# A change to a kernel

A Trainium2 kernel in raw Bass. Each change is traced through the code before it is run; then its result is given, and at the end why.

## The inputs

From the reference program:

~~~python
kernel_name = 'mk_seq_postln_d1_jaxref_r8_49c361'
_drawn_inputs = setup_inputs
def setup_inputs(seed: int=0):
    np.random.seed(seed)
    _w = jnp.asarray
    def _L0_attn_setup():
        import jax, jax.numpy as jnp
        import numpy as np
        N_HEAD = 16
        N_EMBED = 256
        N_BLOCK = 256
        THETA = 10000.0
        def _rope_cos_sin(n_head, head_dim):
            freqs = THETA ** (-(jnp.arange(0, head_dim, 2, dtype=jnp.float32) / head_dim))
            t = jnp.arange(n_head, dtype=jnp.float32)
            ang = jnp.outer(t, freqs)
            return (jnp.cos(ang)[None, :, None, :], jnp.sin(ang)[None, :, None, :])
        def _apply_rope(x, cos, sin):
            B, H, T, hd = x.shape
            xp = x.reshape(B, H, T, hd // 2, 2)
            a, b = (xp[..., 0], xp[..., 1])
            out = jnp.stack([a * cos - b * sin, a * sin + b * cos], axis=-1)
            return out.reshape(B, H, T, hd)
        key = jax.random.key(seed)
        ks = jax.random.split(key, 5)
        E = N_EMBED
        x = jax.random.normal(ks[0], (2, 256, E), dtype=jnp.float32)
        s = 1.0 / np.sqrt(E)
        w_attn = jax.random.normal(ks[1], (E, 3 * E), dtype=jnp.float32) * s
        b_attn = jnp.zeros((3 * E,), dtype=jnp.float32)
        w_proj = jax.random.normal(ks[2], (E, E), dtype=jnp.float32) * s
        b_proj = jnp.zeros((E,), dtype=jnp.float32)
        return {'x': x, 'w_attn': w_attn, 'b_attn': b_attn, 'w_proj': w_proj, 'b_proj': b_proj}
    _L0_attn_in = _L0_attn_setup()
    def _L0_ffn_setup():
        import jax, jax.numpy as jnp
        import numpy as np
        D_MODEL = 256
        FFN = 512
        N_EXPERTS = 8
        TOP_K = 2
        key = jax.random.key(seed)
        k1, k2, k3, k4 = jax.random.split(key, 4)
        scale = 0.02
        hidden_states = jax.random.normal(k1, (4, 128, D_MODEL), dtype=jnp.float32)
        router_w = jax.random.normal(k2, (N_EXPERTS, D_MODEL), dtype=jnp.float32) * scale
        ws = jax.random.normal(k3, (N_EXPERTS, 2 * FFN, D_MODEL), dtype=jnp.float32) * scale
        w2s = jax.random.normal(k4, (N_EXPERTS, D_MODEL, FFN), dtype=jnp.float32) * scale
        return {'hidden_states': hidden_states, 'router_w': router_w, 'ws': ws, 'w2s': w2s}
    _L0_ffn_in = _L0_ffn_setup()
    _d = {'L0_attn_x': _L0_attn_in['x'], 'L0_attn_w_attn': _L0_attn_in['w_attn'], 'L0_attn_b_attn': _L0_attn_in['b_attn'], 'L0_attn_w_proj': _L0_attn_in['w_proj'], 'L0_attn_b_proj': _L0_attn_in['b_proj'], 'L0_ffn_router_w': _L0_ffn_in['router_w'], 'L0_ffn_ws': _L0_ffn_in['ws'], 'L0_ffn_w2s': _L0_ffn_in['w2s']}
    _x0 = _d['L0_attn_x']
    _d['L0_attn_x'] = jax.random.normal(jax.random.fold_in(jax.random.key(seed), 1), (4, 512, 256), dtype=_x0.dtype)
    del _x0
    return _d
def setup_inputs(seed=0):
    import zlib
    import numpy as np
    out = dict(_drawn_inputs(seed))
    spreads = {'L0_attn_b_attn': (0.0, 0.751), 'L0_attn_b_proj': (0.0, 0.1)}
    factors = {'L0_ffn_router_w': 3.812, 'L0_ffn_ws': 3.319, 'L0_ffn_w2s': 3.322}
    for name, (base, spread) in spreads.items():
        noise = np.random.default_rng([zlib.crc32(name.encode()), seed]).standard_normal(out[name].shape)
        drawn = base * np.exp(spread * noise) if base else spread * noise
        out[name] = jnp.asarray(drawn.astype(out[name].dtype))
    for name, factor in factors.items():
        out[name] = (out[name] * factor).astype(out[name].dtype)
    return out
~~~

## The kernel

This version passes the check below. Parts that the changes do not touch are left out, as marked.

~~~python
import concourse.bass as bass
from concourse import mybir
from contextlib import ExitStack
import numpy as np
F32 = mybir.dt.float32
BF16 = mybir.dt.bfloat16
F16 = mybir.dt.float16
I32 = mybir.dt.int32
U32 = mybir.dt.uint32
ALU = mybir.AluOpType
ACT = mybir.ActivationFunctionType
AX = mybir.AxisListType
P = 128
B, T, E = 4, 512, 256
H, HD = 16, 16
NTOK = B * T
NTT = NTOK // P
TT = T // P
KC = E // P
NG = 4
GH = H // NG
NU = B * NG
# ... lines 23 to 28 left out
MPARTS = 2
SKM = SK + MPARTS * GH
NX, FF, TOPK = 8, 512, 2
REGION = NTOK
NTILES = NTOK * TOPK // P + NX - 1
# ... lines 34 to 41 stand in the diff
EPS = 1e-5
LOW = -3e38
# ... lines 44 to 48 left out
NSG, NTG = 10, 5
# ... lines 50 to 55 left out
def block_kernel(nc, x, xT, w_attn, b_attn, w_proj, b_proj, router_wT, w1T, w2T, cos_sin, cf, cb, kones, tokid, unused, out):
    ctx = ExitStack()
    with ctx:
        def sb(name, shape, dt=F32):
            return ctx.enter_context(nc.sbuf_tensor(name, shape, dt))
        def sem(name):
            return ctx.enter_context(nc.semaphore(name))
# ... lines 63 to 65 left out
        x1_dram = dram("x1_rows", (NTOK + P, ROW), F32)
        acc_dram = dram("sum_rows", (NTOK + P, E), F32)
        W1 = sb("W1", [P, SPARE + NUNIT * UNIT])
        w1h = W1[:, :].bitcast(F16)
        CF = sb("CF", [P, cf.shape[1]])
        ident = CF[:, 0:P]
        iota8, ebase8 = CF[:, 128:136], CF[:, 136:144]
        thr16, tri8, jidx = CF[:, 144:160], CF[:, 160:224], CF[:, 224:224 + NTAB]
        CB = sb("CB", [P, 8 * P], BF16)
        identb, maskT, tri, onesb = (CB[:, n * P:(n + 1) * P] for n in range(4))
# ... lines 76 to 80 left out
        X1 = sb("X1", [P, TT, E])
        X1S = sb("X1S", [P, TT, ROW])
# ... lines 83 to 94 left out
        TAB = sb("TAB", [1, 2, NLIST], I32)
# ... lines 96 to 107 left out
        NP = [sb(f"NP{p}", [P, TT, MPARTS * GH], BF16) for p in range(2)]
# ... lines 109 to 114 left out
        XT1 = sb("XT1", [P, TT, KC, P])
# ... lines 116 to 121 left out
        MRUN = sb("MRUN", [P, NX], BF16)
        MSUM = sb("MSUM", [P, NX])
        DL = sb("DL", [P, TT])
        EX = sb("EX", [P, TT])
        SM = sb("SM", [P, TT])
# ... lines 127 to 141 stand in the diff
        WA = W1[:, 0:2304].rearrange("p (k f) -> p k f", k=3)
        WR = W1[:, 2304:3840].rearrange("p (k f) -> p k f", k=3)
# ... lines 144 to 163 left out
        NF = sb("NF", [P, NX])
        GE = sb("GE", [P, NX, 16])
        NT = sb("NT", [P, NX])
        CT = sb("CT", [P, NX])
        FT = sb("FT", [P, NX])
        TAKEN = sb("TAKEN", [P, NX])
# ... lines 170 to 176 stand in the diff
        PS = ctx.enter_context(nc.psum_tensor("PS", [P, 8, 512], F32))
        bank = [PS[:, n, :] for n in range(8)]
        Sb = [bank[0], bank[1]]
        STb = [PS[:, 2 + 2 * n:4 + 2 * n, :] for n in range(2)]
        Ob = bank[6]
        MISC = bank[7]
        Ot = MISC.rearrange("p (i h d) -> p i h d", i=TT, h=GH)
        maxb = Ob.bitcast(BF16)
        s_zero, s_wv, s_bqk, s_bv = sem("s_zero"), sem("s_wv"), sem("s_bqk"), sem("s_bv")
        s_wqk = [sem(f"s_wqk{k}") for k in range(KC)]
        s_const, s_rope, s_x = sem("s_const"), sem("s_rope"), [sem(f"s_x{b}") for b in range(B)]
        s_sync = {n: sem("a_" + n) for n in ("init", "one", "dve", "wr", "bias", "bc", "ps", "vps", "qf", "h", "r", "m", "l", "v", "rb")}
        a = s_sync
# ... lines 190 to 200 stand in the diff
        G, U, XP, HP, YP = bank[0], bank[1], bank[2], bank[3], bank[4]
        XPh = XP.bitcast(F16)
        def nth(j):
            return 16 * (j // TRIO + 1)
# ... lines 205 to 259 left out
        def _(dve):
            t = Tally()
            def link(ins):
                ins.then_inc(a["dve"], 1)
                dve.wait_ge(a["dve"], t.step())
# ... lines 265 to 270 stand in the diff
            dve.memset(MRUN[:, :], 0.0).then_inc(s["mrun"], 1)
            for p in range(2):
                dve.memset(VA[p][:, :, :, :], float(E) ** 0.5)
# ... lines 274 to 347 left out
        def after(first, *waits):
            if not first:
                for eng, which, value in waits:
                    settle(eng, which, value)
        def settle(eng, which, value):
            if not isinstance(value, int):
                value = eng.to_reg(value)
                eng.wait_ge(which, 1)
            eng.wait_ge(which, value)
        def early(b, k, n):
            return isinstance(b, int) and b * NG + k < n
# ... lines 359 to 362 left out
        AT_AT = {(2, 5): 0, (2, 9): 1}
        OUT_AT = {(2, 7): 0, (3, 1): 1}
# ... lines 365 to 388 stand in the diff
            return isinstance(b, int) and b == B
        def live(b, k, lag):
            if not isinstance(b, int):
                return True
            return 0 <= b * NG + k - lag < NU
        TB = bank[5:7]
# ... lines 395 to 441 left out
        def _(pool):
            t = Tally()
            def link(ins):
                ins.then_inc(s["pool"], 1)
                settle(pool, s["pool"], t.step())
            def fill_v(b, k):
                v, g = b * NG + k - 1, (k - 1) % NG
                row = b if k else b - 1
# ... lines 450 to 454 left out
            def maxima(b, g):
# ... lines 456 to 458 left out
                part = [NP[p][:, :, r * GH:(r + 1) * GH] for r in range(MPARTS)]
# ... lines 460 to 463 left out
            def inverse_std(b, h):
                two = slice(2 * h, 2 * h + 2)
                settle(pool, s["var"], b * 2 + h + 1)
                link(pool.tensor_scalar(VE[:, two, :], MV[:, two, 1:2], EPS, XSCALE ** -2, ALU.add, ALU.mult))
                pool.tensor_tensor(RS[:, two, :], VE[:, two, :], MHALF[:, :].unsqueeze(1).broadcast_to([P, 2, 1]), ALU.pow).then_inc(s["rs"], 1)
            def normal_rows(b, h):
                settle(pool, s["rs"], b * 2 + h + 1)
                for n in (2 * h, 2 * h + 1):
                    last = pool.tensor_scalar(X1[:, n, :], XB[:, n, :], MV[:, n, 0:1], RS[:, n, :], ALU.subtract, ALU.mult)
                last.then_inc(s["x1"], 1)
            def x1_low(b):
                pool.wait_ge(s["x1"], b * 2 + 2)
# ... lines 476 to 482 stand in the diff
                pool.wait_ge(s["f2"], 1)
                pool.tensor_tensor(ROOT[0][:, :], F2[1][:, :], MHALF[:, :], ALU.pow)
                pool.tensor_tensor(ROOT[1][:, :], F2[1][:, :], HALF[:, :], ALU.pow).then_inc(s["root"], 1)
                pool.wait_ge(s["root"], 1)
                pool.tensor_scalar(SW[:, :], ROOT[0][:, :], WSCALE, None, ALU.mult).then_inc(s["sc"], 1)
                pool.tensor_scalar(CW[:, :], ROOT[1][:, :], 1.0 / (WSCALE * XSCALE), None, ALU.mult).then_inc(s["sc"], 1)
                pool.wait_ge(s["sc"], 2)
            def weights_low(u):
                pool.wait_ge(s["hi"], u + 1)
                link(pool.tensor_scalar(WLO[:, :], W1[:, SPARE + u * UNIT:SPARE + (u + 1) * UNIT], SW[:, :], None, ALU.mult))
                pool.tensor_tensor(w1h[:, (2 * u + 1) * UNIT:(2 * u + 2) * UNIT], WLO[:, :], w1h[:, 2 * u * UNIT:(2 * u + 1) * UNIT],
                                   ALU.subtract).then_inc(s["lop"], 1)
# ... lines 495 to 515 left out
            def lows(b, k):
                for u in POOL_LOW.get((b, k), ()):
                    weights_low(u)
            for k in range(NG):
                step(0, k, False, False)
            for k in range(NG):
                step(1, k, routing=False)
            for b in range(2, B):
                for k in range(NG):
                    if (b, k) == (2, 0):
# ... lines 526 to 533 stand in the diff
            def gather(j):
                q = j % TRIO
                pool.wait_ge(s["cp"], j + 1)
# ... lines 537 to 543 stand in the diff
                if j:
# ... lines 545 to 578 stand in the diff
            def exps(b, k, n):
                v = b * NG + k - 2
                act.wait_ge(s["ST"], v * NTG + n + 1)
                after(early(b, k, 3), (act, s["pv"], (v - 1) * 3 + (1, 1, 2, 2, 3)[n]))
# ... lines 583 to 586 left out
            def ao_columns(b, h, src):
                act.wait_ge(s["at"], b * 2 + h + 1)
                act.activation(XT1[:, 2 * h:2 * h + 2, :, :].rearrange("p n k t -> p (n k t)"), src, ACT.Copy).then_inc(s["atc"], 1)
# ... lines 590 to 600 left out
            def squares(c):
# ... lines 602 to 604 left out
                act.activation(W1[:, 0:SPARE], W1[:, bass.ds(SPARE + c * 2 * UNIT, 2 * UNIT)], ACT.Square,
                               accum_out=SQ[:, bass.ds(c, 1)]).then_inc(s["sq"], 1)
            def weights_high(units):
                for u in range(*units):
                    if u == 0:
                        act.wait_ge(s["sc"], 2)
                    if u - 2 in POOL_UNITS:
                        act.wait_ge(s["lop"], on_pool(u - 2))
                    elif u >= 2:
                        act.wait_ge(s["lo"], u - 1 - on_pool(u - 2))
                    act.activation(w1h[:, 2 * u * UNIT:(2 * u + 1) * UNIT], W1[:, SPARE + u * UNIT:SPARE + (u + 1) * UNIT], ACT.Copy,
                                   scale=SW[:, :]).then_inc(s["hi"], 1)
# ... lines 617 to 631 stand in the diff
                        exps(b, k, ST_AT[n])
                    if n == 1 and live(b, k, 3):
# ... lines 634 to 671 left out
            def result(j):
                act.wait_ge(f["yp"], j + 1)
                act.wait_ge(f["ws"], j + 1)
                if j >= TRIO:
                    act.wait_ge(s_acc, (j - TRIO + 1) * 16)
                act.activation(YS[j % TRIO], YP[:, 0:E], ACT.Copy, scale=WS[:, j:j + 1]).then_inc(f["ys"], 1)
            columns(0)
            for h in range(2):
                ao_columns(B - 1, h, TB[h])
            for j in range(NTILES):
                if j + 1 < NTILES:
                    columns(j + 1)
# ... lines 684 to 698 stand in the diff
        def _(dve):
            t = Tally()
            def link(ins):
                ins.then_inc(s["dve"], 1)
                settle(dve, s["dve"], t.step())
            def reduces(b, k, n):
# ... lines 705 to 708 left out
                for h, i, at in granule(n):
                    w = (i + 1) * P
                    src = Sb[n % 2][:, at:at + w]
# ... lines 712 to 735 left out
            def mark(ins):
                ins.then_inc(s["dve"], 1)
                return t.step()
            done = {}
            def route(r, part):
# ... lines 741 to 756 left out
                    done["float"] = mark(dve.tensor_copy(MIF[:, :, :], MIX[:, :, :]))
# ... lines 758 to 766 left out
                elif part == 6:
                    dve.wait_ge(s["rkp"], r + 1)
                    dve.tensor_tensor(RK[:, :, :], MISC[:, 0:TT * NX].rearrange("p (n e) -> p n e", e=NX),
                                      ebase8.unsqueeze(1).broadcast_to([P, TT, NX]), ALU.add).then_inc(s["rk"], 1)
                elif part == 7:
                    dve.wait_ge(s["rk"], r + 1)
# ... lines 773 to 777 left out
                elif part == 8:
                    settle(dve, s["dve"], done["slot"])
                    for k in range(TOPK):
                        last = dve.tensor_reduce(SLF[:, :, k], RKO[k][:, :, :], AX.X, ALU.add)
# ... lines 782 to 884 stand in the diff
            def step(b, k, tails=True, routing=True):
                for n in range(NSG):
# ... lines 887 to 889 left out
                        normalise(b, k)
# ... lines 891 to 907 stand in the diff
                dve.tensor_scalar(TL[:, :, k], TF[:, :], 2.0, 256.0 + k, ALU.mult, ALU.add)
            dve.tensor_scalar(ACC[:, 0:P], ONESF[:, :], DF[:, :], None, ALU.mult)
            link(dve.tensor_scalar(ACC[:, P:NCOL], ONESF[:, 0:NTILES], DF[:, :], None, ALU.mult))
# ... lines 911 to 920 left out
                        dve.tensor_scalar(F2[1][:, :], F2[0][:, :], 1e-30, None, ALU.max).then_inc(s["f2"], 1)
# ... lines 922 to 927 left out
            for j in range(NTILES):
# ... lines 929 to 935 left out
                dve.scalar_tensor_tensor(HH, U, CW[:, :], SIL, ALU.mult, ALU.mult).then_inc(f["h"], 1)
                if j == 0:
                    post(B - 1, 1, TB[1])
                dve.wait_ge(f["th"], j + 1)
# ... lines 940 to 966 stand in the diff
            def S(b, k, n):
# ... lines 968 to 1064 left out
            def slots(r, dst, reader):
                pe.wait_ge(*reader)
                pe.wait_ge(s["ab"], r + 1)
                for i in range(TT * TOPK):
                    last = mm(dst[:, 0:P], A16[:, i, :], B16[:, i, :], start=(i == 0), stop=(i == TT * TOPK - 1))
                last.then_inc(s["tm"], 1)
            def step(b, k, tails=True, routing=True):
                u, r = b * NG + k, b - 1
                if k == 3 and tails:
# ... lines 1074 to 1081 stand in the diff
                    if live(b, k, 0):
                        S(b, k, n)
# ... lines 1084 to 1087 left out
                    if routing and (k, n) == LOGITS_AT:
                        logits(b - 2, reader)
                        reader = (s["lg"], r)
# ... lines 1091 to 1098 stand in the diff
                    if n == MAXT_AT and live(b, k, 1):
                        maxT(b, k)
                    if tails and (k, n) in AT_AT:
                        h = AT_AT[k, n]
                        ao_T(r, h, reader)
                        reader = (s["atc"], r * 2 + h + 1)
                    if tails and (k, n) in OUT_AT:
                        h = OUT_AT[k, n]
                        out_proj(r, h, reader)
                        reader = (s["res"], r * 2 + h + 1)
                    if tails and (k, n) in XT_AT:
                        h = XT_AT[k, n]
                        x1_T(r, h, reader)
                        reader = (s["xt"], r * 2 + h + 1)
# ... lines 1113 to 1119 stand in the diff
            pe.wait_ge(a["qf"], 4 * B)
            pe.wait_ge(a["v"], 8)
# ... lines 1122 to 1125 left out
            for b in range(2, B):
                for k in range(NG):
                    if (b, k) == (2, 0):
                        pe.wait_ge(s["sq"], KC * NX + 1)
                        pe.wait_ge(s["Sf"], b * NG * NSG)
# ... lines 1131 to 1174 left out
            pe.wait_ge(s["tab"], 1)
            pe.wait_ge(s_w, 16 * (FF // P))
            pe.wait_ge(s["exp"], NU * NTG)
            rows_T(0)
            for h in range(2):
                ao_T(r, h, (s["nrm"], NU), TB[h])
            pe.wait_ge(s["lop"], len(POOL_UNITS))
# ... lines 1182 to 1189 stand in the diff
                    rows_T(j + 1)
                if j == 0:
                    out_proj(r, 0, (s["atc"], r * 2 + 1), TB[0])
                up(j, e)
                if j == 0:
                    out_proj(r, 1, (s["atc"], r * 2 + 2), TB[1])
# ... lines 1196 to 1208 stand in the diff
                    mm(MISC[:, 0:NX], onesb, MRUN[:, :], start=True, stop=True).then_inc(s["cnt"], 1)
                hidden_T(j)
                e_before = e
            down(NTILES - 1, e_before)
        d = {n: sem("d_" + n) for n in ("stat", "var", "ve", "rs", "nm", "out")}
        CTILES = 2
        NCHUNK = NTT // CTILES
        s_in, s_out = [sem(f"s_in{c}") for c in range(NCHUNK)], sem("s_out")
# ... lines 1217 to 1233 left out
        def _(pool):
            for c in range(NCHUNK):
                row = slice(c * CTILES, (c + 1) * CTILES)
                pool.wait_ge(d["ve"], c + 1)
                pool.tensor_tensor(RSA[:, row, :], VEA[:, row, :], MHALF[:, :].unsqueeze(1).broadcast_to([P, CTILES, 1]), ALU.pow).then_inc(d["rs"], 1)
        @block.vector
        def _(dve):
            def statistics(c):
# ... lines 1242 to 1250 left out
                row = slice(c * CTILES, (c + 1) * CTILES)
                dve.tensor_scalar(VEA[:, row, :], MVA[:, row, 1:2], EPS * XSCALE ** 2, None, ALU.add).then_inc(d["ve"], 1)
            def shift(c):
                row = slice(c * CTILES, (c + 1) * CTILES)
# ... lines 1255 to 1269 left out
def constants():
# ... lines 1271 to 1279 left out
    row, col = np.arange(P)[:, None], np.arange(P)[None, :]
# ... lines 1281 to 1313 left out
~~~

## The check

Each version is built for the chip and then run in the instruction-level simulator with its race detector on. The run must end, and the outputs must be finite and agree with the reference within bounds. A version can fail by a data race, a semaphore race, a deadlock, NaN or inf, wrong values, a read of memory that it has not written, or a refusal by the build. The simulator fills memory that was never written with NaN and refuses most reads of bytes that still belong to an earlier tile.

## Change 1, to the kernel above

~~~diff
--- before.py
+++ after.py
@@ -34,8 +34,7 @@
 TRIO = 3
 NTAB = P
 NLIST = NTILES + TRIO
-NEARLY = ((B - 1) * T * TOPK - NX * (P - 1) + P - 1) // P
-NLATE = NTILES - NEARLY
+LISTS = [0] + [(n * T * TOPK - NX * (P - 1) + P - 1) // P for n in (B - 2, B - 1)] + [NTILES]
 NSLOT = P
 NCOL = NX * (REGION // P) + NTILES
 ROW = E + TOPK
@@ -127,15 +126,18 @@
         RK = sb("RK", [P, TT, NX])
         RKO = [sb(f"RKO{k}", [P, TT, NX]) for k in range(TOPK)]
         SLF = sb("SLF", [P, TT, TOPK])
-        S8, C8, V8, TL = (sb(n, [P, TT, TOPK]) for n in ("S8", "C8", "V8", "TL"))
+        TL = sb("TL", [P, TT, TOPK])
+        PLACE = sb("PLACE", [P, 2, TT * TOPK], F16)
+        VALUE = sb("VALUE", [P, TT * TOPK], F16)
         TF = sb("TF", [P, TT])
         DF = sb("DF", [P, 1])
-        IO128 = sb("IO128", [P, P])
+        COUNT = sb("COUNT", [P, P], F16)
         A16 = sb("A16", [P, TT * TOPK, P], F16)
         B16 = sb("B16", [P, TT * TOPK, P], F16)
         SHIFT = sb("SHIFT", [P, P])
         ACC = sb("ACC", [P, NCOL])
-        SLI = sb("SLI", [P, TT, TOPK], I32)
+        SLI = sb("SLI", [P, TT * TOPK], I32)
+        PLI = sb("PLI", [P, 2, TT * TOPK], I32)
         CODE, BIT = (sb(n, [P, NCOL], I32) for n in ("CODE", "BIT"))
         TD = sb("TD", [P, NCOL, 1 + TOPK], I32)
         TDF = TD[:, :, :].bitcast(F32)
@@ -170,7 +172,7 @@
         STEPS = sb("STEPS", [P, NX])
         LEFT = sb("LEFT", [P, NX])
         G8 = sb("G8", [P, NX, NX])
-        GJ, GP = (XT1[0:1, :, :, :].rearrange("p n k t -> p (n k t)")[:, n * NLIST * NX:(n + 1) * NLIST * NX].rearrange("p (j e) -> p j e", e=NX) for n in range(2))
+        GJ, GP = (sb(n, [1, NTILES - LISTS[2], NX]) for n in ("GJ", "GP"))
         EJ = sb("EJ", [1, NLIST])
         PJ = sb("PJ", [1, NLIST])
         RJ = sb("RJ", [1, NLIST])
@@ -190,11 +192,12 @@
         s_pb = [sem(f"s_pb{c}") for c in range(4)]
         names = ("S", "Sf", "np", "pool", "qm", "ST", "exp", "pv", "va", "ocp", "ot", "rc", "nrm",
                  "mt", "at", "atc", "ap", "res", "x1", "xb", "tp", "xt", "lgp", "lg", "mc", "rkp", "rk", "mrun", "dve", "dl", "ex",
-                 "ab", "tm", "tacc", "dec", "cp", "cnt", "var", "rs", "wts", "tab", "xh", "xl", "sq", "sqp", "f2", "root", "sc", "hi", "lo", "lop")
+                 "ab", "tm", "tacc", "dec", "cp", "cnt", "nf", "var", "rs", "wts", "tab", "xh", "xl", "sq", "sqp", "f2", "root", "sc", "hi", "lo", "lop")
         s = {n: sem("b_" + n) for n in names}
         s_kq = [sem(f"s_kq{g}") for g in range(NG)]
         s_w1 = [sem(f"s_w1{n}") for n in range(NUNIT // 4)]
-        s_xb, s_x1w, s_rows, s_w = sem("s_xb"), sem("s_x1w"), sem("s_rows"), sem("s_w")
+        s_x1w, s_rows = ([sem(f"s_{n}{b}") for b in range(B)] for n in ("x1w", "rows"))
+        s_xb, s_w = sem("s_xb"), sem("s_w")
         f = {n: sem("c_" + n) for n in ("xt", "xgt", "g", "u", "sil", "h", "th", "ht", "yp", "ys", "ws")}
         s_g = [sem(f"s_xg{q}") for q in range(TRIO)]
         s_acc = sem("s_acc")
@@ -265,6 +268,8 @@
             dve.memset(AO[:, 0:2, :], 0.0).then_inc(a["init"], 1)
             dve.memset(ONE[:, :], 1.0).then_inc(a["one"], 1)
             dve.memset(MHALF[:, :], -0.5)
+            dve.memset(TAKEN[:, :], 0.0)
+            dve.memset(STEPS[:, :], 0.0)
             dve.memset(HALF[:, :], 0.5)
             dve.memset(ONESF[:, :], 1.0)
             dve.memset(SQ[:, :], 0.0).then_inc(s["sq"], 1)
@@ -365,24 +370,26 @@
         POST_AT = {(2, 8): 0, (3, 2): 1}
         XT_AT = {(3, 6): 0, (3, 8): 1}
         LOGITS_AT, GATE_AT, RANKS_AT = (0, 1), (0, 6), (0, 9)
-        ROUTE_AT = {(0, 2): 0, (0, 3): 1, (0, 4): 2, (0, 5): 3, (0, 6): 4, (0, 7): 5, (1, 0): 6, (1, 1): 7, (1, 2): 8, (1, 3): 9, (1, 4): 10,
-                    (1, 5): 11, (1, 6): 12, (1, 7): 13, (2, 1): 14}
+        ROUTE_AT = {(0, 2): (0,), (0, 3): (1,), (0, 4): (2,), (0, 5): (3,), (0, 6): (4,), (0, 7): (5,), (1, 0): (6,), (1, 1): (7,), (1, 2): (8,),
+                    (1, 3): (9,), (1, 4): (10,), (1, 5): (11,), (1, 6): (12,), (1, 7): (13,), (1, 8): (14,), (1, 9): (15, 16), (2, 1): (17,)}
         SLOTS_AT = (2, 0)
         SQUARES_AT = {(0, 1, 9): (0, 2), (0, 2, 1): (2, 3), (0, 2, 5): (3, 4), (0, 3, 1): (4, 6), (0, 3, 9): (6, 7), (1, 0, 1): (7, 9),
                       (1, 0, 9): (9, 10), (1, 1, 1): (10, 11), (1, 1, 9): (11, 12), (1, 2, 1): (12, 13), (1, 2, 9): (13, 14),
                       (1, 3, 1): (14, 15), (1, 3, 5): (15, 16)}
         X1_HIGH_AT, STORE_AT, ROWS_AT = (3, 9), (0, 5), (1, 6)
-        END_GATE_AT, END_RANKS_AT, END_COUNT_AT, END_SLOTS_AT, END_ROWS_AT = (0, 5), (0, 6), (0, 9), (1, 3), (0, 9)
-        END_ROUTE_AT = {(0, 2): (0, 1), (0, 3): (2, 3), (0, 4): (4, 5), (0, 6): (6, 7), (0, 7): (8, 9), (0, 8): (10, 11, 12, 13), (1, 4): (14, 15)}
+        END_GATE_AT, END_RANKS_AT, END_COUNT_AT, END_ROWS_AT = (1, 2), (1, 6), (0, 0), (2, 5)
+        END_ROUTE_AT = {(0, 2): (0,), (0, 9): (1, 2, 3, 4, 5), (1, 7): (6, 7, 8, 9, 10)}
+        END_TABLE_AT = {(0, 5): (0, 1, 2, 3), (0, 7): (4, 5)}
+        END_DECODE_AT = (0, 8)
         HIGH_AT = {(2, 0, 1): 0, (2, 0, 5): 1, (2, 1, 1): 2, (2, 1, 5): 3, (2, 2, 1): 4, (2, 2, 6): 5, (2, 3, 1): 6, (2, 3, 5): 7,
                    (3, 0, 1): 8, (3, 0, 5): 9, (3, 1, 1): 10, (3, 1, 5): 11, (3, 2, 1): 12, (3, 2, 6): 13, (3, 3, 1): 14, (3, 3, 5): 15,
-                   (4, 0, 1): 16, (4, 0, 3): 17, (4, 0, 7): 18, (4, 0, 8): 19, (4, 0, 9): 20, (4, 1, 0): 21, (4, 1, 1): 22, (4, 1, 3): 23,
+                   (4, 0, 1): 16, (4, 0, 3): 17, (4, 0, 6): 18, (4, 0, 7): 19, (4, 0, 9): 20, (4, 1, 0): 21, (4, 1, 2): 22, (4, 1, 3): 23,
                    (4, 1, 5): 24, (4, 1, 6): 25, (4, 1, 7): 26, (4, 1, 8): 27, (4, 1, 9): 28, (4, 2, 1): 29, (4, 2, 2): 30, (4, 2, 3): 31}
         POOL_LOW = {(2, 0): (0, 1), (2, 1): (2, 3), (2, 2): (4,), (2, 3): (6,), (3, 0): (8, 9), (3, 1): (10, 11), (3, 2): (12,), (3, 3): (14,),
-                    (4, 0): (16, 18), (4, 1): (22,)}
+                    (4, 0): (16, 18, 20)}
         POOL_UNITS = sum(POOL_LOW.values(), ())
-        LOW_AT = {(2, 2, 7): (5,), (2, 3, 7): (7,), (3, 2, 7): (13,), (3, 3, 7): (15,), (4, 0, 5): (17,), (4, 1, 1): (19, 20, 21),
-                  (4, 1, 6): (23, 24, 25), (4, 1, 8): (26, 27), (4, 2, 1): (28,), (4, 2, 5): (29, 30, 31)}
+        LOW_AT = {(2, 2, 7): (5,), (2, 3, 7): (7,), (3, 2, 7): (13,), (3, 3, 7): (15,), (4, 0, 3): (17,), (4, 0, 6): (19,), (4, 0, 8): (21,),
+                  (4, 0, 9): (22, 23), (4, 1, 5): (24, 25), (4, 1, 8): (26, 27), (4, 2, 2): (28, 29), (4, 2, 5): (30, 31)}
         def on_pool(u):
             return sum(v <= u for v in POOL_UNITS)
         def last_steps(b):
@@ -476,7 +483,7 @@
                 pool.wait_ge(s["xh"], b + 1)
                 pool.tensor_tensor(X1P[:, :, E:2 * E], X1[:, :, :], X1P[:, :, 0:E], ALU.subtract).then_inc(s["xl"], 1)
             def residual(b):
-                after(early(b, 0, 1), (pool, s_x1w, b * 16))
+                after(early(b, 0, 1), (pool, s_x1w[max(b - 1, 0)], 16))
                 settle(pool, s_xb, b * 16 + 16)
                 pool.tensor_tensor(XB[:, :, :], XB[:, :, :], BP[:, :].unsqueeze(1).broadcast_to([P, TT, E]), ALU.add).then_inc(s["xb"], 1)
             def scales():
@@ -526,8 +533,6 @@
                         scales()
                     step(b, k)
             step(B, 0, False, False)
-            residual(B - 1)
-            lows(B, 1)
             def pick(j):
                 column = pool.value_load(TAB[0:1, 0, j:j + 1], min_val=0, max_val=NCOL - 1)
                 pool.tensor_copy(IDXA[:, j, :], TD[:, bass.ds(column, 1), :].rearrange("p o c -> p (o c)")).then_inc(s["cp"], 1)
@@ -537,7 +542,7 @@
                 if j >= TRIO:
                     pool.wait_ge(f["xt"], j - TRIO + 1)
                     pool.wait_ge(f["ws"], j - TRIO + 1)
-                rows = x1_dram[0:(B - 1) * T, :] if j < NEARLY else x1_dram
+                rows = x1_dram if j >= LISTS[2] else x1_dram[0:(B - 1 if j >= LISTS[1] else B - 2) * T, :]
                 pool.indirect_dma_start(XGR[q], None, rows, bass.IndirectOffsetOnAxis(ap=IDXA[:, j, 0:1], axis=0)).then_inc(s_g[q], 16)
             def add_result(j):
                 pool.wait_ge(f["ys"], j + 1)
@@ -545,34 +550,34 @@
                     pool.wait_ge(s_acc, j * 16)
                 pool.indirect_dma_start(acc_dram, bass.IndirectOffsetOnAxis(ap=IDXA[:, j, 0:1], axis=0), YS[j % TRIO], None,
                                         compute_op=ALU.add).then_inc(s_acc, 16)
-            pool.wait_ge(s["tab"], 1)
-            pool.wait_ge(s["dec"], 1)
+            def list_ready(i):
+                pool.wait_ge(s["tab"], i + 1)
+                pool.wait_ge(s["dec"], i + 1)
+                for b in range(B - 2 + i) if i == 0 else (B - 3 + i,):
+                    pool.wait_ge(s_rows[b], 16)
+                    pool.wait_ge(s_x1w[b], 16)
+            list_ready(0)
             for j in range(TRIO):
                 pick(j)
-            pool.wait_ge(s_rows, 16 * (B - 1))
-            pool.wait_ge(s_x1w, 16 * (B - 1))
             pool.wait_ge(s_zero, 2 * 16)
             pool.wait_ge(s["ST"], NU * NTG)
             for j in range(TRIO):
                 gather(j)
-            for h in range(2):
-                inverse_std(B - 1, h)
-                normal_rows(B - 1, h)
-            for j in range(TRIO, NEARLY):
-                pick(j)
+            residual(B - 1)
+            PICKS = {0: (3, 4), 1: (5, 6), 2: (7, 8), 5: (9, 10), 6: (11, 12), 7: (13, 14), 8: (15, 16)}
             for j in range(NTILES):
                 n = j + TRIO
-                if n == NEARLY:
-                    pool.wait_ge(s["tab"], 2)
-                    pool.wait_ge(s["dec"], 2)
-                    pool.wait_ge(s_rows, 16 * B)
-                    pool.wait_ge(s_x1w, 16 * B)
+                for m in PICKS.get(j, (n,) if LISTS[2] <= n < NTILES else ()):
+                    if m in LISTS[1:3]:
+                        list_ready(LISTS.index(m))
+                    pick(m)
                 if n < NTILES:
-                    if n >= NEARLY:
-                        pick(n)
                     gather(n)
                 if j:
                     add_result(j - 1)
+                if 1 <= j < 3:
+                    inverse_std(B - 1, j - 1)
+                    normal_rows(B - 1, j - 1)
             add_result(NTILES - 1)
         @block.scalar
         def _(act):
@@ -617,15 +622,15 @@
             def x1_high(b):
                 act.wait_ge(s["x1"], b * 2 + 2)
                 if b:
-                    act.wait_ge(s_rows, 16 * b)
+                    act.wait_ge(s_rows[b - 1], 16)
                 act.activation(X1P[:, :, 0:E], X1[:, :, :], ACT.Copy).then_inc(s["xh"], 1)
             def store_rows(b):
                 act.wait_ge(s["xl"], b + 1)
                 act.wait_ge(s["wts"], b + 1)
-                act.dma_start(x1_dram[b * T:(b + 1) * T, :].rearrange("(n p) f -> p n f", p=P), X1S[:, :, :]).then_inc(s_rows, 16)
+                act.dma_start(x1_dram[b * T:(b + 1) * T, :].rearrange("(n p) f -> p n f", p=P), X1S[:, :, :]).then_inc(s_rows[b], 16)
             def store_x1(b):
                 act.wait_ge(s["x1"], b * 2 + 2)
-                act.dma_start(acc_dram[bass.ds(b * T, T), :].rearrange("(n p) f -> p n f", p=P), X1[:, :, :]).then_inc(s_x1w, 16)
+                act.dma_start(acc_dram[bass.ds(b * T, T), :].rearrange("(n p) f -> p n f", p=P), X1[:, :, :]).then_inc(s_x1w[b], 16)
             def step(b, k, tails=True, routing=True):
                 for n in range(NSG):
                     if n in ST_AT and live(b, k, 2):
@@ -684,15 +689,15 @@
                 silu(j)
                 if j:
                     result(j - 1)
-                if j == 2:
+                if j == 4:
                     for h in range(2):
                         x1_columns(B - 1, h, TB[h])
                     x1_high(B - 1)
-                elif j == 3:
+                elif j == 5:
                     store_x1(B - 1)
-                elif j == 4:
+                elif j == 6:
                     gate_exp(B - 1)
-                elif j == 6:
+                elif j == 8:
                     store_rows(B - 1)
             result(NTILES - 1)
         @block.vector
@@ -782,103 +787,93 @@
                     done["slot"] = mark(last)
                     settle(dve, s["dve"], done["sum"])
                     if r:
-                        dve.wait_ge(s_rows, 16 * r)
+                        dve.wait_ge(s_rows[r - 1], 16)
                     done["first"] = mark(dve.reciprocal(X1W[:, :, 0], SM[:, :]))
                 elif part == 9:
                     settle(dve, s["dve"], done["slot"])
-                    link(dve.tensor_copy(SLI[:, :, :], SLF[:, :, :]))
-                    link(dve.tensor_scalar(SLI[:, :, :], SLI[:, :, :], P - 1, None, ALU.bitwise_and))
-                    done["row"] = mark(dve.tensor_copy(S8[:, :, :], SLI[:, :, :]))
+                    link(dve.tensor_copy(SLI[:, :], SLF[:, :, :].rearrange("p n k -> p (n k)")))
+                    dve.tensor_scalar(PLI[:, 0, :], SLI[:, :], P - 1, None, ALU.bitwise_and)
+                    link(dve.tensor_scalar(PLI[:, 1, :], SLI[:, :], 7, None, ALU.arith_shift_right))
+                    done["place"] = mark(dve.tensor_copy(PLACE[:, :, :], PLI[:, :, :]))
+                elif part == 10:
                     settle(dve, s["dve"], done["first"])
                     dve.tensor_tensor(X1W[:, :, 1], X1W[:, :, 0], EX[:, :], ALU.mult).then_inc(s["wts"], 1)
                     done["count"] = mark(dve.tensor_reduce(MSUM[:, :], MC[:, :, :].rearrange("p n e -> p e n"), AX.X, ALU.add))
-                elif part == 10:
+                    settle(dve, s["dve"], done["place"])
+                    done["value"] = mark(dve.scalar_tensor_tensor(VALUE[:, :], PLACE[:, 0, :], -2.0, TL[:, :, :].rearrange("p n k -> p (n k)"),
+                                                                  ALU.mult, ALU.add))
                     settle(dve, s["dve"], done["count"])
                     dve.tensor_tensor(MRUN[:, :], MRUN[:, :], MSUM[:, :], ALU.add).then_inc(s["mrun"], 1)
-                    settle(dve, s["dve"], done["row"])
-                    dve.tensor_tensor(C8[:, :, :], SLF[:, :, :], S8[:, :, :], ALU.subtract)
-                    done["value"] = mark(dve.scalar_tensor_tensor(V8[:, :, :], S8[:, :, :], -2.0, TL[:, :, :], ALU.mult, ALU.add))
-                elif part == 11:
-                    dve.tensor_tensor(A16[:, :, :], jidx.unsqueeze(1).broadcast_to([P, TT * TOPK, P]),
-                                      S8[:, :, :].rearrange("p n k -> p (n k)").unsqueeze(2).broadcast_to([P, TT * TOPK, P]), ALU.is_equal)
-                elif part in (12, 13):
+                elif part in (11, 12, 13, 14):
+                    side, i = (part - 11) // 2, slice((part - 11) % 2 * TT, (part - 11) % 2 * TT + TT)
+                    last = dve.tensor_tensor((A16, B16)[side][:, i, :], COUNT[:, :].unsqueeze(1).broadcast_to([P, TT, P]),
+                                             PLACE[:, side, i].unsqueeze(2).broadcast_to([P, TT, P]), ALU.is_equal)
+                    done["equal", part] = mark(last)
+                elif part in (15, 16):
+                    i = slice((part - 15) * TT, (part - 14) * TT)
+                    settle(dve, s["dve"], done["equal", part - 2])
                     settle(dve, s["dve"], done["value"])
-                    column, value = (v[:, :, :].rearrange("p n k -> p (n k)") for v in (C8, V8))
-                    for i in range((part - 12) * TT, (part - 11) * TT):
-                        last = dve.tensor_scalar(B16[:, i, :], IO128[:, :], column[:, i:i + 1], value[:, i:i + 1], ALU.is_equal, ALU.mult)
-                    if part == 13:
+                    last = dve.tensor_tensor(B16[:, i, :], B16[:, i, :], VALUE[:, i].unsqueeze(2).broadcast_to([P, TT, P]), ALU.mult)
+                    if part == 16:
                         last.then_inc(s["ab"], 1)
-                elif part == 14:
-                    src = {B - 2: bank[1], B - 1: TB[0]}.get(r, MISC)[:, 0:P]
+                elif part == 17:
+                    src = (TB[0] if r == B - 1 else MISC)[:, 0:P]
                     dve.wait_ge(s["tm"], r + 1)
                     done["shift"] = mark(dve.tensor_scalar(SHIFT[:, :], src, 0.5, 2.0 * (r * T - NTOK) - 256.0, ALU.is_gt, ALU.mult))
                     dve.tensor_tensor(ACC[:, 0:P], src, ACC[:, 0:P], ALU.add).then_inc(s["tacc"], 1)
                     dve.wait_ge(s["tacc"], r + 1)
                     settle(dve, s["dve"], done["shift"])
                     done["acc"] = mark(dve.tensor_tensor(ACC[:, 0:P], ACC[:, 0:P], SHIFT[:, :], ALU.add))
-                elif part == 15:
-                    settle(dve, s["dve"], done["acc"])
-                    if r == B - 1:
-                        dve.wait_ge(s["cp"], NEARLY)
-                    link(dve.tensor_copy(CODE[:, :], ACC[:, :]))
-                    link(dve.tensor_scalar(BIT[:, :], CODE[:, :], 1, None, ALU.bitwise_and))
-                    link(dve.tensor_copy(TDF[:, :, 2], BIT[:, :]))
-                    dve.tensor_scalar(TDF[:, :, 1], TDF[:, :, 2], -1.0, 1.0, ALU.mult, ALU.add)
-                    dve.tensor_scalar(TD[:, :, 0], CODE[:, :], 1, None, ALU.arith_shift_right).then_inc(s["dec"], 1)
+            def decode(i):
+                settle(dve, s["dve"], done["acc"])
+                if i:
+                    dve.wait_ge(s["cp"], LISTS[i])
+                link(dve.tensor_copy(CODE[:, :], ACC[:, :]))
+                link(dve.tensor_scalar(BIT[:, :], CODE[:, :], 1, None, ALU.bitwise_and))
+                link(dve.tensor_copy(TDF[:, :, 2], BIT[:, :]))
+                dve.tensor_scalar(TDF[:, :, 1], TDF[:, :, 2], -1.0, 1.0, ALU.mult, ALU.add)
+                dve.tensor_scalar(TD[:, :, 0], CODE[:, :], 1, None, ALU.arith_shift_right).then_inc(s["dec"], 1)
             def weights_low(units):
                 for u in units:
                     dve.wait_ge(s["hi"], u + 1)
                     dve.scalar_tensor_tensor(w1h[:, (2 * u + 1) * UNIT:(2 * u + 2) * UNIT], W1[:, SPARE + u * UNIT:SPARE + (u + 1) * UNIT], SW[:, :],
                                              w1h[:, 2 * u * UNIT:(2 * u + 1) * UNIT], ALU.mult, ALU.subtract).then_inc(s["lo"], 1)
-            def early_table():
-                dve.wait_ge(s["cnt"], 1)
-                link(dve.tensor_copy(NF[:, :], bank[0][:, 0:NX]))
-                link(dve.tensor_tensor(GE[:, :, 1:16], NF[:, :].unsqueeze(2).broadcast_to([P, NX, 15]),
-                                       thr16[:, 1:16].unsqueeze(1).broadcast_to([P, NX, 15]), ALU.is_ge))
-                link(dve.tensor_reduce(FT[:, :], GE[:, :, 1:16], AX.X, ALU.add))
-                link(dve.tensor_tensor(G8[:, :, :], tri8.rearrange("p (a b) -> p a b", a=NX),
-                                       FT[:, :].unsqueeze(1).broadcast_to([P, NX, NX]), ALU.mult))
-                link(dve.tensor_reduce(CT[:, :], G8[:, :, :], AX.X, ALU.add))
-                places(0, NEARLY)
-                link(dve.tensor_tensor(GP[:, 0:NEARLY, :], GJ[:, 0:NEARLY, :], FT[0:1, :].unsqueeze(1).broadcast_to([1, NEARLY, NX]), ALU.mult))
-                link(dve.tensor_reduce(PJ[:, 0:NEARLY], GP[:, 0:NEARLY, :], AX.X, ALU.add))
-                link(dve.tensor_tensor(PJ[:, 0:NEARLY], jidx[0:1, 0:NEARLY], PJ[:, 0:NEARLY], ALU.subtract))
-                entries(0, NEARLY)
-                link(dve.tensor_tensor(TAKEN[:, :], FT[:, :], CT[:, :], ALU.subtract))
-                link(dve.tensor_scalar(TAKEN[:, :], TAKEN[:, :], float(NEARLY), 0.0, ALU.add, ALU.max))
-                link(dve.tensor_tensor(TAKEN[:, :], TAKEN[:, :], FT[:, :], ALU.min))
-                dve.tensor_tensor(STEPS[:, 0:NX - 1], TAKEN[:, 1:NX], TAKEN[:, 0:NX - 1], ALU.subtract)
-                link(dve.tensor_scalar(STEPS[:, NX - 1:NX], TAKEN[:, NX - 1:NX], -1.0, None, ALU.mult))
-            def places(first, count):
-                link(dve.tensor_tensor(GJ[:, 0:count, :], CT[0:1, :].unsqueeze(1).broadcast_to([1, count, NX]),
-                                       jidx[0:1, 0:count].unsqueeze(2).broadcast_to([1, count, NX]), ALU.is_le))
-                link(dve.tensor_reduce(EJ[:, 0:count], GJ[:, 0:count, :], AX.X, ALU.add))
-            def entries(first, count):
-                link(dve.scalar_tensor_tensor(RJ[:, 0:count], EJ[:, 0:count], float(REGION // P), PJ[:, 0:count], ALU.mult, ALU.add))
-                link(dve.tensor_copy(TAB[:, 0, first:first + count], RJ[:, 0:count]))
-                dve.tensor_scalar(TAB[:, 1, first:first + count], EJ[:, 0:count], float(NX - 1), None, ALU.min).then_inc(s["tab"], 1)
-            def late_table(part):
+            def table(i, part):
+                first, count, full = LISTS[i], LISTS[i + 1] - LISTS[i], i < 2
                 if part == 0:
-                    dve.wait_ge(s["cnt"], 2)
-                    link(dve.tensor_copy(NF[:, :], MISC[:, 0:NX]))
-                    link(dve.tensor_tensor(GE[:, :, :], NF[:, :].unsqueeze(2).broadcast_to([P, NX, 16]),
-                                           thr16.unsqueeze(1).broadcast_to([P, NX, 16]), ALU.is_gt))
-                    link(dve.tensor_reduce(NT[:, :], GE[:, :, :], AX.X, ALU.add))
+                    dve.wait_ge(s["cnt"], i + 1)
+                    dve.tensor_copy(NF[:, :], (bank[0][:, 0:NX], MISC[:, P:P + NX], MISC[:, 0:NX])[i]).then_inc(s["nf"], 1)
+                    dve.wait_ge(s["nf"], i + 1)
+                    least = 1 if full else 0
+                    link(dve.tensor_tensor(GE[:, :, least:16], NF[:, :].unsqueeze(2).broadcast_to([P, NX, 16 - least]),
+                                           thr16[:, least:16].unsqueeze(1).broadcast_to([P, NX, 16 - least]), ALU.is_ge if full else ALU.is_gt))
+                    link(dve.tensor_reduce(FT[:, :], GE[:, :, least:16], AX.X, ALU.add))
                 elif part == 1:
-                    link(dve.tensor_tensor(LEFT[:, :], NT[:, :], TAKEN[:, :], ALU.subtract))
+                    link(dve.tensor_tensor(LEFT[:, :], FT[:, :], TAKEN[:, :], ALU.subtract))
                     dve.tensor_tensor(NT[:, :], LEFT[:, :], STEPS[:, :], ALU.subtract)
                     link(dve.tensor_tensor(G8[:, :, :], tri8.rearrange("p (a b) -> p a b", a=NX),
                                            LEFT[:, :].unsqueeze(1).broadcast_to([P, NX, NX]), ALU.mult))
                     link(dve.tensor_reduce(CT[:, :], G8[:, :, :], AX.X, ALU.add))
                 elif part == 2:
-                    places(NEARLY, NLATE)
+                    link(dve.tensor_tensor(GJ[:, 0:count, :], CT[0:1, :].unsqueeze(1).broadcast_to([1, count, NX]),
+                                           jidx[0:1, 0:count].unsqueeze(2).broadcast_to([1, count, NX]), ALU.is_le))
+                    link(dve.tensor_reduce(EJ[:, 0:count], GJ[:, 0:count, :], AX.X, ALU.add))
                 elif part == 3:
-                    link(dve.tensor_tensor(GP[:, 0:NLATE, :], GJ[:, 0:NLATE, :], NT[0:1, :].unsqueeze(1).broadcast_to([1, NLATE, NX]), ALU.mult))
-                    link(dve.tensor_reduce(PJ[:, 0:NLATE], GP[:, 0:NLATE, :], AX.X, ALU.add))
-                    link(dve.tensor_tensor(PJ[:, 0:NLATE], jidx[0:1, 0:NLATE], PJ[:, 0:NLATE], ALU.subtract))
+                    link(dve.tensor_tensor(GP[:, 0:count, :], GJ[:, 0:count, :], NT[0:1, :].unsqueeze(1).broadcast_to([1, count, NX]), ALU.mult))
+                    link(dve.tensor_reduce(PJ[:, 0:count], GP[:, 0:count, :], AX.X, ALU.add))
+                    link(dve.tensor_tensor(PJ[:, 0:count], jidx[0:1, 0:count], PJ[:, 0:count], ALU.subtract))
                 elif part == 4:
-                    link(dve.tensor_scalar(PJ[:, 0:NLATE], PJ[:, 0:NLATE], TAKEN[0:1, 0:1], None, ALU.add))
-                    entries(NEARLY, NLATE)
+                    link(dve.tensor_scalar(PJ[:, 0:count], PJ[:, 0:count], TAKEN[0:1, 0:1], None, ALU.add))
+                    link(dve.scalar_tensor_tensor(RJ[:, 0:count], EJ[:, 0:count], float(REGION // P), PJ[:, 0:count], ALU.mult, ALU.add))
+                    link(dve.tensor_copy(TAB[:, 0, first:first + count], RJ[:, 0:count]))
+                    dve.tensor_scalar(TAB[:, 1, first:first + count], EJ[:, 0:count], float(NX - 1), None, ALU.min).then_inc(s["tab"], 1)
+                elif part == 5:
+                    link(dve.tensor_tensor(FT[:, :], LEFT[:, :], CT[:, :], ALU.subtract))
+                    link(dve.tensor_scalar(FT[:, :], FT[:, :], float(count), 0.0, ALU.add, ALU.max))
+                    link(dve.tensor_tensor(FT[:, :], FT[:, :], LEFT[:, :], ALU.min))
+                    link(dve.tensor_tensor(TAKEN[:, :], TAKEN[:, :], FT[:, :], ALU.add))
+                    dve.tensor_tensor(STEPS[:, 0:NX - 1], TAKEN[:, 1:NX], TAKEN[:, 0:NX - 1], ALU.subtract)
+                    link(dve.tensor_scalar(STEPS[:, NX - 1:NX], TAKEN[:, NX - 1:NX], -1.0, None, ALU.mult))
             def x1_low(b):
                 settle(dve, s["xh"], b + 1)
                 dve.tensor_tensor(X1P[:, :, E:2 * E], X1[:, :, :], X1P[:, :, 0:E], ALU.subtract).then_inc(s["xl"], 1)
@@ -891,17 +886,21 @@
                     if tails and (k, n) in POST_AT:
                         post(b - 1, POST_AT[k, n], MISC)
                     if routing and not last_steps(b) and (k, n) in ROUTE_AT:
-                        route(b - 2, ROUTE_AT[k, n])
+                        for part in ROUTE_AT[k, n]:
+                            route(b - 2, part)
                     if last_steps(b) and (k, n) in END_ROUTE_AT:
                         for part in END_ROUTE_AT[k, n]:
                             route(b - 2, part)
-                    if last_steps(b) and (k, n) == END_COUNT_AT:
-                        early_table()
+                    if last_steps(b) and (k, n) in END_TABLE_AT:
+                        for part in END_TABLE_AT[k, n]:
+                            table(0, part)
+                    if last_steps(b) and (k, n) == END_DECODE_AT:
+                        decode(0)
                     if (b, k, n) in LOW_AT:
                         weights_low(LOW_AT[b, k, n])
             dve.wait_ge(s_const, 11 * 16)
             dve.tensor_copy(IDH[:, :], ident)
-            dve.tensor_scalar(IO128[:, :], jidx, float(P), None, ALU.mult)
+            dve.tensor_copy(COUNT[:, :], jidx)
             dve.tensor_scalar(DF[:, :], DUMP[:, 0:1], 2.0, None, ALU.mult)
             link(dve.tensor_copy(TF[:, :], TOK[:, 0:TT]))
             for k in range(TOPK):
@@ -940,27 +939,46 @@
                 if j:
                     dve.wait_ge(f["yp"], j)
                 dve.tensor_copy(HT.rearrange("p k t -> p (k t)"), HP).then_inc(f["ht"], 1)
-                if j == 3:
+                if j == 0:
+                    for part in range(11, 15):
+                        route(B - 2, part)
+                elif j == 1:
+                    for part in range(15, 17):
+                        route(B - 2, part)
+                elif j == 2:
+                    route(B - 2, 17)
+                    for part in range(2):
+                        table(1, part)
+                elif j == 3:
+                    for part in range(2, 5):
+                        table(1, part)
+                elif j == 4:
+                    table(1, 5)
+                    decode(1)
+                elif j == 5:
                     x1_low(B - 1)
                     for part in range(4):
                         route(B - 1, part)
-                elif j == 4:
+                elif j == 6:
                     for part in range(4, 6):
                         route(B - 1, part)
-                elif j == 5:
+                elif j == 7:
                     for part in range(6, 11):
                         route(B - 1, part)
-                elif j == 6:
-                    for part in range(11, 14):
+                elif j == 8:
+                    for part in range(11, 17):
                         route(B - 1, part)
-                elif j == 7:
-                    route(B - 1, 14)
-                    late_table(0)
-                elif j == 8:
-                    route(B - 1, 15)
-                    late_table(1)
-                elif 9 <= j < 12:
-                    late_table(j - 7)
+                elif j == 9:
+                    route(B - 1, 17)
+                    for part in range(2):
+                        table(2, part)
+                elif j == 10:
+                    for part in range(2, 4):
+                        table(2, part)
+                elif j == 11:
+                    table(2, 4)
+                elif j == 12:
+                    decode(2)
         @block.tensor
         def _(pe):
             mm = nc.tensor.matmul
@@ -1074,8 +1092,8 @@
                     reader = (s["atc"], r * 2 + 2)
                 elif k == 0 and routing:
                     reader = (s["xt"], r * 2)
-                elif k == 1 and routing:
-                    reader = (s["rk"], r)
+                elif (k == 1 and routing and not last_steps(b)) or (k == 2 and last_steps(b)):
+                    reader = (s["rk"], min(r, B - 1))
                 else:
                     reader = None if early(b, k, 4) else (s["nrm"], u - 3)
                 for n in range(NSG):
@@ -1091,8 +1109,6 @@
                     if routing and not last_steps(b) and (k, n) == SLOTS_AT:
                         slots(b - 2, MISC, reader)
                         reader = (s["tacc"], r)
-                    if last_steps(b) and (k, n) == END_SLOTS_AT:
-                        slots(b - 2, bank[1], (s["Sf"], NU * NSG))
                     if n == OT_AT and live(b, k, 3):
                         outputs_T(b, k, reader)
                         reader = (s["nrm"], u - 2)
@@ -1113,7 +1129,7 @@
                     if routing and (k, n) == (END_RANKS_AT if last_steps(b) else RANKS_AT):
                         ranks(b - 2, reader)
                     if last_steps(b) and (k, n) == END_COUNT_AT:
-                        pe.wait_ge(s["mrun"], B)
+                        pe.wait_ge(s["mrun"], B - 1)
                         pe.wait_ge(s["Sf"], NU * NSG)
                         mm(bank[0][:, 0:NX], onesb, MRUN[:, :], start=True, stop=True).then_inc(s["cnt"], 1)
             pe.wait_ge(s_const, 11 * 16)
@@ -1182,8 +1198,8 @@
             pe.wait_ge(s["lo"], NUNIT - len(POOL_UNITS))
             e_before = None
             for j in range(NTILES):
-                if j == NEARLY:
-                    pe.wait_ge(s["tab"], 2)
+                if j in LISTS[1:3]:
+                    pe.wait_ge(s["tab"], LISTS.index(j) + 1)
                 e = expert(j)
                 gate(j, e)
                 if j + 1 < NTILES:
@@ -1196,13 +1212,19 @@
                 if j:
                     down(j - 1, e_before)
                 if j == 2:
+                    slots(r - 1, MISC, (s["nrm"], NU))
+                    pe.wait_ge(s["mrun"], B)
+                    mm(MISC[:, P:P + NX], onesb, MRUN[:, :], start=True, stop=True).then_inc(s["cnt"], 1)
+                elif j == 4:
                     for h in range(2):
                         x1_T(r, h, None, TB[h])
-                elif j == 3:
+                elif j == 5:
+                    pe.wait_ge(s["tacc"], B - 1)
+                    pe.wait_ge(s["nf"], 2)
                     logits(r, None)
-                elif j == 5:
+                elif j == 7:
                     ranks(r, (s["lg"], B))
-                elif j == 7:
+                elif j == 9:
                     slots(r, TB[0], (s["xt"], B * 2))
                     pe.wait_ge(s["rk"], B)
                     pe.wait_ge(s["mrun"], B + 1)
~~~

### Trace

1. Inventory, in diff order.
 - `LISTS` replaces `NEARLY`/`NLATE`.
 - Buffers: `TL` stays. `PLACE`, `VALUE`, `COUNT` (F16) and `PLI` replace `S8`, `C8`, `V8`, `IO128`. `GJ`/`GP` leave `XT1`.
 - Semaphores: `nf` is new; `s_rows` and `s_x1w` become one per batch.
 - `TAKEN`/`STEPS` get a memset. The ROUTE/END/HIGH/LOW/POOL tables are rescheduled.
 - Pool: `residual` wait, `list_ready`, `PICKS`, later `inverse_std`/`normal_rows`.
 - ACT: per-batch waits and later end actions.
 - DVE: route parts 9..17, `decode(i)`, `table(i, part)`, work spread over j=0..12.
 - PE: readers, count matmul at (0,0), slots(2) in `MISC` at j=2, later end work.

2. Constants. NTILES = 32+7 = 39. (2048-1016+127)//128 = 9 and (3072-1016+127)//128 = 17, so `LISTS` = [0, 9, 17, 39]. The widest list is 22, which equals `GJ`'s `NTILES - LISTS[2]`. The 9 is ceil((2048-1016)/128), so nine full tiles always exist after two batches, and 17 after three. Gathers below 9 may read only rows 0..1023.

3. Space and semaphores. Per partition, 1408+256+32+16+64 bytes come and 96+512 go: about +1.2 KiB. The total cannot be formed. Semaphores grow by 7 to about 135.

4. Is the table arithmetic right? `CT` is an inclusive sum, so `FT = clamp(LEFT-CT+count, 0, LEFT)` is what the list takes, and `TAKEN` adds it. `STEPS` telescopes: j - sum(LEFT-STEPS) + TAKEN[0] = j - sum(LEFT) + TAKEN[e]. With zeroed `TAKEN`/`STEPS`, list 0 reduces to the old early table. The memsets stand before first use. Column 0 of `GE` is unwritten for full lists, and the reduce starts at `least` = 1.

5. F16 values. `PLACE` holds row 0..127 and column slot>>7, 0..127. `COUNT` holds 0..127. `VALUE` = 2·token+256+k-2·row stays within 2..1279 for token below 512, exact in F16, and the old `B16` stored the same product. The int32 mask and shift are on int32 SBUF.

6. DVE read-after-write. `PLI` is settled by link, then `PLACE` is marked and settled in part 10 before `VALUE`. Parts 11..14 follow that settle. Parts 15/16 settle `done["equal", 13]`/`14`, and the count at 14 includes A16's marks. `A16`/`B16` for r=2 are rewritten at j=0, after r=1's part 17 waited `tm` >= 2; r=3 at j=8 comes after `tm` >= 3 at j=2.

7. `MRUN` and `cnt`. mrun runs memset 1, r=0 2, r=1 3. The PE count at (4,0,0) waits for 3. DVE rewrites `MRUN` in route(2) part 10 at (1,7), after `table(0,0)` waited `cnt` >= 1 at (0,5). The second count waits 4; route(3) part 10 at j=7 is behind `cnt` >= 2 at j=2. Bank 0 becomes G after `tab` >= 1, past the `NF` copy.

8. `MISC` in the tail of attention. Does dropping the rk reader at (4,1) open a race? END_RANKS is now (1,6), so rk's wait moves to k=2, as coded: `min(r, B-1)` = 3. `ranks` does not update `reader`, so outputs_T after it in the same step would be exposed. The value of `OT_AT` is left out. The old schedule placed ranks at (0,6) with the same shape, which a passing run allows only if the transpose comes no later than n=6. Ranks then waits `nrm` >= 15, and the (4,2) transpose waits `rk` >= 3. That order holds.

9. `MISC` at j=2: slots(2) writes columns 0..127 after `nrm` 16, then the count writes columns 128..135. Can DVE read the first while PE writes the second, same bank? DVE's part 17 stands after `dve.wait_ge(f["th"], j + 1)`, raised by `hidden_T(2)`, issued after both. The Trainium skill's TensorE page says matmuls complete in program order, so no overlap. start=True clears bits, not data. logits(3) waits `tacc` 3 and `nf` 2, covering both DVE readers.

10. Cyclic waits over weight units. DVE (4,0,6) low 19 waits ACT (4,0,7), needing lo of 17, done at n=3. DVE (4,0,8) low 21 waits ACT (4,1,0), needing lo >= 6: 5,7,13,15,17,19. DVE (4,0,9) lows 22, 23 wait ACT (4,1,2) and (4,1,3). ACT (4,1,2) may first run gate_exp, needing dl; route parts 1..5 precede `weights_low` in the same n. Unit 22 waits `lop` 15, pool unit 20, which waits hi 21 from ACT (4,0,9). Unit 23 needs lo of 21, from n=8. Does ACT (4,1,0..3) need DVE (4,1)? DVE's step has three unseen lines (887-889) before `normalise`; nothing printed makes PE's ST depend on it. Pool's order of lows against maxima is also unseen. Counts: 15 on Pool plus 17 on DVE = 32.

11. Later lows: (4,1,5) waits ACT (4,1,6), whose unit 25 needs lo 9 = unit 23. Then (4,1,8), (4,2,2) and (4,2,5) wait for units 27, 29, 31 at (4,1,7), (4,2,1), (4,2,3). Each chain ends.

12. Pool's final loop. Picks: 0..2, then 3,4 / 5,6 / 7,8 at j=0..2; 9,10 at j=5 through 15,16 at j=8; 17 at j=14. Gather n=9 at j=6 follows its pick. `decode(1)` at DVE j=4 waits `cp` >= 9, reached at Pool j=2; Pool j=5 waits `dec` 2. `decode(2)` at j=12 needs `cp` 17, Pool j=8, before Pool j=14 needs `dec` 3. No cycle.

13. DRAM and `X1`. `list_ready(0)` waits rows/x1w 0 and 1; i=1 waits batch 2; i=2 waits batch 3. Could `add_result` meet store_x1(2)? `residual(B - 1)` waits `s_x1w[2]` before the loop. It also frees `X1` for normal_rows(3). `x1_high(3)` and part 8 wait `s_rows[2]`; earlier batches were waited for in turn.

14. Final schedule: x1 reaches 8 at Pool j=2, needing `ys` 2 from ACT j=2. PE x1_T and ACT columns come at j=4, x1_low and logits at j=5, gate_exp at j=6, ranks at j=7, store_rows at j=8 after `wts` from DVE j=7, slots at j=9 after `ab` from j=8. PE j=9 and j=17 wait `tab` 2 and 3, produced at DVE j=3 and j=11.

15. Weighing. No printed line gives a fault. The riskiest new access is the count matmul sharing `MISC` with slots(2), closed by `dve.wait_ge(f["th"], j + 1)` ahead of part 17. What remains is a deadlock through unseen lines around the early lows at (4,0,8)/(4,0,9) or Pool unit 20. The forecast is a pass.

Verdict before the run: it passes the check (chance of passing: 82 in 100).

### Result

The version passed the check. It also gave the right result on a Trainium2 chip.

## Why change 1 passed

A near version failed with a data race:

~~~text
RaceCondition: Single-core race (core 0)
WRITE(XT1) without proper synchronization with prior op READ(XT1) which is DVE instruction #848, but this WRITE is only synchronized with DVE instructions through #845.
Prior Instruction I-3719 : DVE TensorTensor wait:S[b_dve]>=96 out=[dt.float32@XT1_set+336:[[1024, 1], [1, 64]]] in=[dt.float32@XT1_set:[[1024, 1], [1, 64]], dt.float32@NT_set:[[8, 1], [0, 8], [1, 8]]] op=AluOpType.mult  update:S[b_dve]++1
Current Instruction I-2524 : ACT Activation wait:S[b_tp]>=7 out=[dt.float32@XT1_set:[[1024, 128], [1, 512]]] in=[dt.float32@PS_set+2560:[[4096, 128], [1, 512]], 0, 0.00048828125, 0] func=ActivationFunctionType.Copy  update:S[b_xt]++1
~~~

From that version to this one:

~~~diff
--- before.py
+++ after.py
@@ -173,5 +173,5 @@
         LEFT = sb("LEFT", [P, NX])
         G8 = sb("G8", [P, NX, NX])
-        GJ, GP = (XT1[0:1, :, :, :].rearrange("p n k t -> p (n k t)")[:, n * NLIST * NX:(n + 1) * NLIST * NX].rearrange("p (j e) -> p j e", e=NX) for n in range(2))
+        GJ, GP = (sb(n, [1, NTILES - LISTS[2], NX]) for n in ("GJ", "GP"))
         EJ = sb("EJ", [1, NLIST])
         PJ = sb("PJ", [1, NLIST])
~~~

The change interleaves the second list's table with the last batch's normalisation. At j = 3 the DVE runs `table(1, 2)` to `table(1, 4)`. At j = 4 the PE runs `x1_T`, and ACT's `x1_columns(B - 1, h, TB[h])` overwrites `XT1`.

In the near version `GJ` and `GP` were slices of partition 0 of `XT1`. Its message names the `GP` multiply of part 3. The input has 64 elements, 8 entries by 8 experts, so this is list 1 (17 - 9). The output starts at +336 = 42 · 8. The ACT copy waits only for `b_tp` >= 7, the first half of batch 3. The message says this orders it with the DVE only through #845, while the read is #848.

The PE reaches `x1_T` after `down(3)`, which likely needs only the `HT` copy that precedes the table parts at j = 3. Now `GJ, GP = (sb(n, [1, NTILES - LISTS[2], NX]) ...)` gives them bytes that no `XT1` writer touches.

The kernel before the change could share: `early_table` raised `tab` in `entries`, after its last use of `GJ` and `GP`, and the PE awaits `tab` before `ao_T`. `late_table` started behind `cnt` >= 2, long after the `XT1` copies of j = 2. The deciding rule, that an overwrite must be ordered after the earlier read, comes from the message.

The trace in hindsight. The forecast was right, but the trace never tested the riskiest place. Step 1 notes that "`GJ`/`GP` leave `XT1`" and step 3 only sizes them; no step asks what the j = 3 table and the j = 4 columns would do to shared bytes. Step 15 names the `MISC` sharing instead, whose closing in step 9 is sound.

Step 11 is false in "units 27, 29, 31 at (4,1,7)...": `HIGH_AT` puts unit 27 at (4,1,8); 26 is at (4,1,7). The chain still ends.

Step 8 rested on the left-out `OT_AT`. Step 10 left open three unseen DVE lines and Pool's order of lows. The pass settles these for this version: no race or deadlock was reported.

To carry over. When table work is moved earlier, between steps of another batch, check each scratch view that borrows a larger buffer against the new time of that buffer's next writer, and find the wait that orders the two.
